# A change to a kernel

A Trainium2 kernel in raw Bass. Each change is traced through the code before it is run; then its result is given, and at the end why.

## The reference

~~~python
import numpy as np
import jax
import jax.numpy as jnp
def _softmax(x, axis=-1):
    return jax.nn.softmax(x, axis=axis)
def _gelu(x):
    return jax.nn.gelu(x, approximate=True)
def _silu(x):
    return jax.nn.silu(x)
def _sigmoid(x):
    return jax.nn.sigmoid(x)
def _layernorm(x, axis=-1, eps=1e-05):
    m = jnp.mean(x, axis=axis, keepdims=True)
    v = jnp.var(x, axis=axis, keepdims=True)
    return (x - m) / jnp.sqrt(v + eps)
def _scatter_add(tgt, idx, src, axis=0):
    return tgt.at[idx].add(src)
def _segment_sum(src, seg, n):
    return jax.ops.segment_sum(src, seg, n)
kernel_name = 'mk_cond_seq_d1_seqx_r8_de44b3'
def setup_inputs(seed: int=0):
    np.random.seed(seed)
    _w = jnp.asarray
    def _rec_inputs():
        import jax
        import jax.numpy as jnp
        _rk = jax.random.key(seed)
        x = -0.0003929 + 0.9999 * jax.random.normal(jax.random.fold_in(_rk, 1), (8, 128, 256), jnp.float32)
        _lenS = 128 - jax.random.randint(jax.random.fold_in(_rk, 7), (8,), 0, max(1, 128 // 4) + 1, jnp.int32)
        _lenS2 = 128 - jax.random.randint(jax.random.fold_in(_rk, 8), (8,), 0, max(1, 128 // 4) + 1, jnp.int32)
        pos_BxS = jnp.broadcast_to(jnp.arange(128, dtype=jnp.int32), (8, 128))
        cond_2048 = 0.00782532 + 1.00527 * jax.random.normal(jax.random.fold_in(_rk, 12), (8, 256), jnp.float32)
        return (x, pos_BxS, cond_2048)
    x, pos_BxS, cond_2048 = _rec_inputs()
    def _L0_cond_setup():
        import jax, jax.numpy as jnp
        import numpy as np
        HIDDEN, NQ, NKV, HD, INTER = (256, 8, 1, 32, 1024)
        B, S = (4, 256)
        EPS = 1e-06
        ROPE_BASE = 10000.0
        def ada_rms(x, t, w, tw):
            n = x * jax.lax.rsqrt(jnp.mean(jnp.square(x), axis=-1, keepdims=True) + EPS)
            scale = t @ tw.T
            return n * (w * (1.0 + scale))[:, None, :]
        def apply_rope(x, pos_ids):
            half = HD // 2
            inv_freq = 1.0 / ROPE_BASE ** (jnp.arange(0, HD, 2, dtype=jnp.float32) / HD)
            ang = pos_ids.astype(jnp.float32)[:, :, None] * inv_freq
            cos = jnp.concatenate([jnp.cos(ang), jnp.cos(ang)], axis=-1)[:, None]
            sin = jnp.concatenate([jnp.sin(ang), jnp.sin(ang)], axis=-1)[:, None]
            x1, x2 = (x[..., :half], x[..., half:])
            rot = jnp.concatenate([-x2, x1], axis=-1)
            return x * cos + rot * sin
        key = jax.random.key(seed)
        ks = jax.random.split(key, 12)
        f32 = jnp.float32
        inp = {'x': jax.random.normal(ks[0], (B, S, HIDDEN), f32), 'pos_ids': jnp.broadcast_to(jnp.arange(S, dtype=jnp.int32), (B, S)), 'time_emb': jax.random.normal(ks[1], (B, HIDDEN), f32), 'ln1_w': jnp.ones((HIDDEN,), f32), 'ln1_tw': jax.random.normal(ks[2], (HIDDEN, HIDDEN), f32) * 0.02, 'ln2_w': jnp.ones((HIDDEN,), f32), 'ln2_tw': jax.random.normal(ks[3], (HIDDEN, HIDDEN), f32) * 0.02, 'Wq': jax.random.normal(ks[4], (NQ * HD, HIDDEN), f32) * 0.02, 'Wk': jax.random.normal(ks[5], (NKV * HD, HIDDEN), f32) * 0.02, 'Wv': jax.random.normal(ks[6], (NKV * HD, HIDDEN), f32) * 0.02, 'Wo': jax.random.normal(ks[7], (HIDDEN, NQ * HD), f32) * 0.02, 'Wg': jax.random.normal(ks[8], (INTER, HIDDEN), f32) * 0.02, 'Wu': jax.random.normal(ks[9], (INTER, HIDDEN), f32) * 0.02, 'Wd': jax.random.normal(ks[10], (HIDDEN, INTER), f32) * 0.02}
        return inp
    _L0_cond_all = _L0_cond_setup()
    _L0_cond_in = {k: v for k, v in _L0_cond_all.items() if k in ('ln1_w', 'ln1_tw', 'ln2_w', 'ln2_tw', 'Wq', 'Wk', 'Wv', 'Wo', 'Wg', 'Wu', 'Wd')}
    del _L0_cond_all
    return {'x': x, 'pos_BxS': pos_BxS, 'cond_2048': cond_2048, 'L0_cond_ln1_w': _L0_cond_in['ln1_w'], 'L0_cond_ln1_tw': _L0_cond_in['ln1_tw'], 'L0_cond_ln2_w': _L0_cond_in['ln2_w'], 'L0_cond_ln2_tw': _L0_cond_in['ln2_tw'], 'L0_cond_Wq': _L0_cond_in['Wq'], 'L0_cond_Wk': _L0_cond_in['Wk'], 'L0_cond_Wv': _L0_cond_in['Wv'], 'L0_cond_Wo': _L0_cond_in['Wo'], 'L0_cond_Wg': _L0_cond_in['Wg'], 'L0_cond_Wu': _L0_cond_in['Wu'], 'L0_cond_Wd': _L0_cond_in['Wd']}
def reference(x, pos_BxS, cond_2048, L0_cond_ln1_w, L0_cond_ln1_tw, L0_cond_ln2_w, L0_cond_ln2_tw, L0_cond_Wq, L0_cond_Wk, L0_cond_Wv, L0_cond_Wo, L0_cond_Wg, L0_cond_Wu, L0_cond_Wd):
    import jax
    import jax.numpy as jnp
    def _L0_cond_ref(x, pos_ids, time_emb, ln1_w, ln1_tw, ln2_w, ln2_tw, Wq, Wk, Wv, Wo, Wg, Wu, Wd):
        import jax, jax.numpy as jnp
        import numpy as np
        HIDDEN, NQ, NKV, HD, INTER = (256, 8, 1, 32, 1024)
        B, S = (4, 256)
        EPS = 1e-06
        ROPE_BASE = 10000.0
        def ada_rms(x, t, w, tw):
            n = x * jax.lax.rsqrt(jnp.mean(jnp.square(x), axis=-1, keepdims=True) + EPS)
            scale = t @ tw.T
            return n * (w * (1.0 + scale))[:, None, :]
        def apply_rope(x, pos_ids):
            half = HD // 2
            inv_freq = 1.0 / ROPE_BASE ** (jnp.arange(0, HD, 2, dtype=jnp.float32) / HD)
            ang = pos_ids.astype(jnp.float32)[:, :, None] * inv_freq
            cos = jnp.concatenate([jnp.cos(ang), jnp.cos(ang)], axis=-1)[:, None]
            sin = jnp.concatenate([jnp.sin(ang), jnp.sin(ang)], axis=-1)[:, None]
            x1, x2 = (x[..., :half], x[..., half:])
            rot = jnp.concatenate([-x2, x1], axis=-1)
            return x * cos + rot * sin
        b, s, _ = x.shape
        g = NQ // NKV
        res = x
        h = ada_rms(x, time_emb, ln1_w, ln1_tw)
        q = (h @ Wq.T).reshape(b, s, NQ, HD).transpose(0, 2, 1, 3)
        k = (h @ Wk.T).reshape(b, s, NKV, HD).transpose(0, 2, 1, 3)
        v = (h @ Wv.T).reshape(b, s, NKV, HD).transpose(0, 2, 1, 3)
        q = apply_rope(q, pos_ids)
        k = apply_rope(k, pos_ids)
        qg = q.reshape(b, NKV, g, s, HD)
        scores = jnp.einsum('bkgsd,bktd->bkgst', qg, k) / jnp.sqrt(jnp.float32(HD))
        attn = jax.nn.softmax(scores, axis=-1)
        ctx = jnp.einsum('bkgst,bktd->bkgsd', attn, v)
        ctx = ctx.reshape(b, NQ, s, HD).transpose(0, 2, 1, 3).reshape(b, s, NQ * HD)
        x = res + ctx @ Wo.T
        res = x
        h = ada_rms(x, time_emb, ln2_w, ln2_tw)
        mlp = jax.nn.silu(h @ Wg.T) * (h @ Wu.T) @ Wd.T
        return res + mlp
    x = _L0_cond_ref(x, pos_BxS, cond_2048, L0_cond_ln1_w, L0_cond_ln1_tw, L0_cond_ln2_w, L0_cond_ln2_tw, L0_cond_Wq, L0_cond_Wk, L0_cond_Wv, L0_cond_Wo, L0_cond_Wg, L0_cond_Wu, L0_cond_Wd)
    return x
_drawn_inputs = setup_inputs
def setup_inputs(seed=0):
    import zlib
    import numpy as np
    out = dict(_drawn_inputs(seed))
    spreads = {'L0_cond_ln1_w': (1.0, 0.6), 'L0_cond_ln2_w': (1.0, 0.6)}
    factors = {'cond_2048': 3.129,
     'L0_cond_ln1_tw': 8.0,
     'L0_cond_ln2_tw': 8.411,
     'L0_cond_Wq': 8.0,
     'L0_cond_Wk': 8.0,
     'L0_cond_Wv': 5.585,
     'L0_cond_Wo': 5.607,
     'L0_cond_Wg': 2.953,
     'L0_cond_Wu': 2.68,
     'L0_cond_Wd': 2.681}
    for name, (base, spread) in spreads.items():
        noise = np.random.default_rng([zlib.crc32(name.encode()), seed]).standard_normal(out[name].shape)
        drawn = base * np.exp(spread * noise) if base else spread * noise
        out[name] = jnp.asarray(drawn.astype(out[name].dtype))
    for name, factor in factors.items():
        out[name] = (out[name] * factor).astype(out[name].dtype)
    return out
~~~

## The kernel

This version passes the check below. Parts that the changes do not touch are left out, as marked.

~~~python
from contextlib import ExitStack
import numpy as np
import concourse.bass as bass
from concourse import mybir
F32 = mybir.dt.float32
F32R = mybir.dt.float32r
I32 = mybir.dt.int32
ALU = mybir.AluOpType
ACT = mybir.ActivationFunctionType
AX = mybir.AxisListType
P = 128
B, S, D = 8, 128, 256
HEADS, HD = 8, 32
INTER = 1024
EPS = 1e-6
ROPE_BASE = 10000.0
T = B * S
KT = D // P
QKV = HEADS * HD + 2 * HD
NR = HEADS + 1
HALF = HD // 2
PAIRS = B // 2
HT = T // 2
HB = B // 2
IT = INTER // P
WIDE = 512
SCALE = float(np.float32(1.0) / np.sqrt(np.float32(HD)))
TWO_PI = 2.0 * np.pi
def _cut(x, bits):
    e = np.floor(np.log2(x)) - (bits - 1)
    return float(np.floor(x / 2.0 ** e) * 2.0 ** e)
# ... lines 32 to 34 left out
ROUND = 1.5 * 2.0 ** 23
COARSE = 256.0
PI_LOW = float(np.nextafter(np.float32(np.pi), np.float32(0)))
C_COND, C_LN1, C_LN2, C_FREQ = 0, KT * B, KT * B + KT, KT * B + 2 * KT
C_SMALL = C_FREQ + HALF
C_IDENT, C_MASK, C_SEL = 0, P, P + HEADS
C_CONST = C_SEL + 2 * P
CHUNKS = 1 + 3 * (IT // 2)
W_RING = 6
WARM_UPS = (9, 7, 2)
STACK = 3
KD = STACK * HD
QK_RING = 4
TAB_STEPS = 13
ACT_WEIGHTS = (2, 1, 1, 0, 0, 1, 0, 2)
POOL_WEIGHTS = (1, 1, 1, 0, 0, 0, 0, 1)
SIN_TABLE = "trig_and_small"
MROWS = 2 * 2 * HEADS
assert KD + MROWS == P
def block_program(nc, smalls, pos, x_t, tw1, tw2, wqkv, weights, consts, out_t):
    with ExitStack() as ctx:
        def sb(name, shape, dt=F32):
            return ctx.enter_context(nc.sbuf_tensor(name, shape, dt))
        def sem(name):
            return ctx.enter_context(nc.semaphore(name))
# ... lines 60 to 67 left out
        w_h = sb("w_h", [P, CHUNKS, WIDE], F32R)
        w_l = sb("w_l", [P, CHUNKS, WIDE], F32R)
        ones = sb("ones", [P, P])
        eps = sb("eps", [P, 1])
        gain1 = sb("gain1", [P, KT, B])
        gain2 = sb("gain2", [P, KT, B])
        norm = sb("norm", [P, KT, HT])
        norm_h = sb("norm_h", [P, KT, T], F32R)
        norm_l = sb("norm_l", [P, KT, T], F32R)
        square = sb("square", [P, KT, HT])
        angle = sb("angle", [P, B, HALF])
        turns = sb("turns", [P, B, HALF])
        wrap = sb("wrap", [P, 2, B, HALF])
        trig = sb("trig", [P, 3, B, HALF])
        rms_ln = sb("rms_ln", [P, B])
        rstd1 = sb("rstd1", [P, B])
        by_cos = sb("by_cos", [P, NR, HD])
        by_sin = sb("by_sin", [P, NR, HD])
        turned = sb("turned", [P, 2, NR, HD])
        parts = sb("parts", [P, 2, NR, STACK, HD], F32R)
# ... lines 88 to 104 left out
        def bank(name):
            return ctx.enter_context(nc.psum_tensor(name, [P, WIDE], F32))
        a_ring = [bank(f"a_ring{i}") for i in range(2)]
        v_ring = [bank(f"v_ring{i}") for i in range(2)]
        s_ring = [bank(f"s_ring{i}") for i in range(2)]
        qkv_bank = bank("qkv_bank")
        pv_bank = bank("pv_bank")
        ld_small, ld_pos, ld_tw1, ld_tw2 = sem("ld_small"), sem("ld_pos"), sem("ld_tw1"), sem("ld_tw2")
        ld_x = [sem(f"ld_x{i}") for i in range(PAIRS)]
        ld_wqkv, ld_const = sem("ld_wqkv"), sem("ld_const")
        ld_w = [sem(f"ld_w{i}") for i in range(W_RING)]
        ones_ready, eps_ready, sel_ready = sem("ones_ready"), sem("eps_ready"), sem("sel_ready")
        scale1_done, scale2_done, gain1_ready, gain2_ready = sem("scale1_done"), sem("scale2_done"), sem("gain1_ready"), sem("gain2_ready")
        tab_step = sem("tab_step")
        trig_ready, table_ready = sem("trig_ready"), sem("table_ready")
        sq_ready, ss_done, ln1_ready, rstd1_ready = sem("sq_ready"), sem("ss_done"), sem("ln1_ready"), sem("rstd1_ready")
        xg_ready, xh_ready, xl_ready = sem("xg_ready"), sem("xh_ready"), sem("xl_ready")
        xg_late_ready, xl_late_ready = sem("xg_late_ready"), sem("xl_late_ready")
        wqkvh_ready, wqkvl_ready = sem("wqkvh_ready"), sem("wqkvl_ready")
        wh_ready, wl_ready = sem("wh_ready"), sem("wl_ready")
        qkv_done, qkv_read = sem("qkv_done"), sem("qkv_read")
        rope_step = sem("rope_step")
        turned_ready, hi_ready, lo_ready = sem("turned_ready"), sem("hi_ready"), sem("lo_ready")
        lo0_ready = sem("lo0_ready")
        a_full, a_free = sem("a_full"), sem("a_free")
        v_full, v_free = sem("v_full"), sem("v_free")
        top_hi, top_ready, rows_ready, top_t_ready = sem("top_hi"), sem("top_ready"), sem("rows_ready"), sem("top_t_ready")
        s_full, s_free = sem("s_full"), sem("s_free")
        pv_done, sumln_ready, suminv_ready, ctxn_ready, ctxh_ready, ctxl_ready = (
            sem("pv_done"), sem("sumln_ready"), sem("suminv_ready"), sem("ctxn_ready"), sem("ctxh_ready"), sem("ctxl_ready"))
        wo1_done, x2_ready = sem("wo1_done"), sem("x2_ready")
        sq2_ready, xg2_ready, rstd2_ready = sem("sq2_ready"), sem("xg2_ready"), sem("rstd2_ready")
        h2_ready, h2h_ready, h2l_ready = sem("h2_ready"), sem("h2h_ready"), sem("h2l_ready")
        acth_ready, actl_ready = sem("acth_ready"), sem("actl_ready")
        down_done = sem("down_done")
        down0_done = sem("down0_done")
        y_ready, stored = sem("y_ready"), sem("stored")
        ident = const[:, C_IDENT:C_IDENT + P]
        def toks(b, n=1):
            return slice(b * S, (b + n) * S)
        def half(h):
            return slice(h * HT, (h + 1) * HT)
        def gate_chunk(i):
            return 1 + 3 * (i // 2)
        def qkv_of(b):
            return {1: s_ring[1], 2: s_ring[0]}.get(b, qkv_bank)
        def pv_of(b):
            return qkv_bank if b >= B - 3 and b % 2 else pv_bank
        A_ORDER, V_ORDER = [], []
# ... lines 154 to 166 left out
        A_AT = {k: n for n, k in enumerate(A_ORDER)}
        V_AT = {k: n for n, k in enumerate(V_ORDER)}
# ... lines 169 to 191 left out
        def _(pe):
            def a_slot(key):
                n = A_AT[key]
                if n >= 2:
                    pe.wait_ge(a_free, n - 1)
                return a_ring[n % 2]
            def v_slot(key):
                n = V_AT[key]
                if n >= 2:
                    pe.wait_ge(v_free, n - 1)
                return v_ring[n % 2]
            def three_pass(dst, pairs, first=True, last=True):
                terms = [t for wh, wl, xh, xl in pairs for t in ((wh, xh), (wh, xl), (wl, xh))]
                for n, (w, d) in enumerate(terms):
                    mm = pe.matmul(dst, w, d, start=first and n == 0, stop=last and n == len(terms) - 1)
                return mm
# ... lines 208 to 256 left out
            def scores_t(b, g):
                pe.wait_ge(rows_ready, 2 * b + g + 1)
                n = 2 * b + g
                if n >= 2:
                    pe.wait_ge(s_free, n - 1)
                elif n == 0:
                    pe.wait_ge(qkv_read, 3)
                dst = s_ring[n % 2][:, :]
                heads = slice(4 * g, 4 * g + 4)
                pe.matmul(dst, k_t[:, b % QK_RING, :], q_t[:, b % QK_RING, heads, :].rearrange("p h t -> p (h t)"),
                          start=True, stop=True).then_inc(s_full, 1)
            def values(b):
                pe.wait_ge(s_free, 2 * b + 2)
                if b == B - 3:
                    pe.wait_ge(qkv_read, B)
                elif b >= 1:
                    pe.wait_ge(ctxn_ready, b if b < B - 3 else b - 1)
                for n, w in enumerate((v[:, b, :], ones[:, 0:HD])):
                    for t in range(KT):
                        for j in range(4):
                            at = n * KT * S + t * S
                            mm = pe.matmul(pv_of(b)[HD * j:HD * (j + 1), at:at + S], w, prob[:, b % 2, 4 * t + j, :],
                                           start=True, stop=True, tile_position=(0, HD * j))
                mm.then_inc(pv_done, 1)
            def out_project(h, m):
                pe.wait_ge(wl_ready, 1)
                pe.wait_ge(ctxh_ready, HB * (h + 1))
                pe.wait_ge(ctxl_ready, HB * (h + 1))
                dst = pv_of(B - 2 + m) if h else v_slot(("wo", h, m))
                cols = [slice(k * D + m * P, k * D + (m + 1) * P) for k in range(KT)]
                three_pass(dst[:, :], [(w_h[:, 0, cols[k]], w_l[:, 0, cols[k]], ctx_h[:, k, half(h)], ctx_l[:, k, half(h)])
                                       for k in range(KT)]).then_inc(wo1_done if h else v_full, 1)
            def sum_squares(h):
                dst = a_slot(("ss", h))
                for k in range(KT):
                    pe.wait_ge(sq2_ready, KT * h + k + 1)
                    mm = pe.matmul(dst[:, :], ones[:, :], square[:, k, :], start=k == 0, stop=k == KT - 1)
                mm.then_inc(a_full, 1)
            def gate_up(h, i):
                if i == 0:
                    pe.wait_ge(h2h_ready, KT * (h + 1))
                    pe.wait_ge(h2l_ready, KT * (h + 1))
                pe.wait_ge(wl_ready, gate_chunk(i) + 2)
                for slot, key, n, full in ((a_slot, "g", gate_chunk(i), a_full), (v_slot, "u", gate_chunk(i) + 1, v_full)):
                    dst = slot((key, h, i))
                    cols = [slice(k * 2 * P + i % 2 * P, k * 2 * P + i % 2 * P + P) for k in range(KT)]
                    three_pass(dst[:, :], [(w_h[:, n, cols[k]], w_l[:, n, cols[k]], norm_h[:, k, half(h)], norm_l[:, k, half(h)])
                                           for k in range(KT)]).then_inc(full, 1)
            def down(h, i):
                n = h * IT + i
                chunk = gate_chunk(i) + 2
                pe.wait_ge(wl_ready, chunk + 1)
                pe.wait_ge(actl_ready, n + 1)
                if i == 0 and h == 0:
                    pe.wait_ge(s_free, 2 * B)
                if i == 0 and h == 1:
                    pe.wait_ge(y_ready, KT)
                for m in range(KT):
                    r = slice(i % 2 * D + m * P, i % 2 * D + (m + 1) * P)
                    mm = three_pass(s_ring[m][:, :], [(w_h[:, chunk, r], w_l[:, chunk, r], act_h[:, n % 3, :], act_l[:, n % 3, :])],
                                    first=i == 0, last=i == IT - 1)
                    if m == 0 and i == IT - 1:
                        mm.then_inc(down0_done, 1)
                mm.then_inc(down_done, 1)
            def warm_up(n):
                for _ in range(n):
                    pe.matmul(s_ring[0][:, 0:P], ones[:, :], ones[:, :], start=True, stop=True)
            def first_squares(p):
                pe.wait_ge(sq_ready, p + 1)
                for b in range(2):
                    for k in range(KT):
                        mm = pe.matmul(pv_bank[:, 2 * p + b:2 * p + b + 1], square[:, k, toks(2 * (p % 2) + b)], ones[:, 0:1],
                                       start=k == 0, stop=k == KT - 1)
                mm.then_inc(ss_done, 1)
            pe.wait_ge(ones_ready, 1)
            warm_up(WARM_UPS[0])
            pe.wait_ge(ld_small, 16)
# ... lines 334 to 371 left out
                    values(s - 3)
                if s < B - 2:
                    scores(s, 1)
            turn_top(PAIRS - 1)
            out_project(0, 0)
            scores_t(B - 3, 0)
            out_project(0, 1)
            scores_t(B - 3, 1)
            scores_t(B - 2, 0)
            scores_t(B - 2, 1)
            sum_squares(0)
            values(B - 3)
            values(B - 2)
            scores_t(B - 1, 0)
            scores_t(B - 1, 1)
            gate_up(0, 0)
            values(B - 1)
            gate_up(0, 1)
            out_project(1, 0)
            out_project(1, 1)
            for h in range(2):
                for i in range(IT):
                    if h == 1 or i >= 2:
                        gate_up(h, i)
                    if i >= 2:
                        down(h, i - 2)
                    if h == 0 and i == 4:
                        sum_squares(1)
                down(h, IT - 2)
                down(h, IT - 1)
        @block.scalar
        def _(act_e):
            act_e.dma_start(pos_i[:, :], pos).then_inc(ld_pos, 16)
            def copy(dst, src):
                return nc.scalar.activation(dst, src, ACT.Copy)
            def cut_x(p):
                if p < 2:
                    act_e.wait_ge(xg_ready, p + 1)
                else:
                    act_e.wait_ge(xg_late_ready, p - 1)
                copy(norm_h[:, :, toks(2 * p, 2)], norm[:, :, toks(2 * (p % 2), 2)]).then_inc(xh_ready, 1)
            def square_x(p):
                act_e.wait_ge(ld_x[p], 16)
                if p >= 2:
                    act_e.wait_ge(ss_done, p - 1)
                nc.scalar.activation(square[:, :, toks(2 * (p % 2), 2)], x[:, :, toks(2 * p, 2)], ACT.Square).then_inc(sq_ready, 1)
            def cut_weight(n):
                act_e.wait_ge(ld_w[n % W_RING], 16 * (n // W_RING + 1))
                copy(w_h[:, n, :], w_s[:, n % W_RING, :]).then_inc(wh_ready, 1)
            def take(key):
                n = A_AT[key]
                act_e.wait_ge(a_full, n + 1)
                return a_ring[n % 2]
            def take_key(b):
                if b >= QK_RING:
                    act_e.wait_ge(s_full, 2 * (b - QK_RING) + 2)
                src = take(("k", b))
                copy(k_t[0:KD, b % QK_RING, :], src[0:KD, 0:S]).then_inc(a_free, 1)
            def take_queries(b, g):
                src = take(("q", b, g))
                copy(q_t[0:KD, b % QK_RING, 4 * g:4 * g + 4, :],
                     src[0:KD, :].rearrange("p (h t) -> p h t", h=4)).then_inc(a_free, 1)
# ... lines 434 to 438 left out
            def exps(b, g):
                if b >= 2 and g == 0:
                    act_e.wait_ge(pv_done, b - 1)
                n = 2 * b + g
                act_e.wait_ge(s_full, n + 1)
                nc.scalar.activation(prob[:, b % 2, 4 * g:4 * g + 4, :], s_ring[n % 2][:, :].rearrange("p (h t) -> p h t", h=4),
                                     ACT.Exp, scale=SCALE).then_inc(s_free, 1)
            def invert_sums(b):
                act_e.wait_ge(pv_done, b + 1)
                if b >= 1:
                    act_e.wait_ge(suminv_ready, b)
                nc.scalar.activation(sum_ln[:, :], pv_of(b)[:, KT * S:2 * KT * S], ACT.Ln).then_inc(sumln_ready, 1)
                act_e.wait_ge(sumln_ready, b + 1)
                if b >= 2:
                    act_e.wait_ge(ctxn_ready, b - 1)
                nc.scalar.activation(sum_inv[:, b % 2, :], sum_ln[:, :], ACT.Exp, scale=-1.0).then_inc(suminv_ready, 1)
            def cut_ctx(b):
                act_e.wait_ge(ctxn_ready, b + 1)
                copy(ctx_h[:, :, toks(b)], ctx_n[:, b % 2, :, :]).then_inc(ctxh_ready, 1)
            def square_x2(h, m):
                if h:
                    act_e.wait_ge(a_full, A_AT[("ss", 0)] + 1)
                    act_e.wait_ge(x2_ready, m + 1)
                else:
                    act_e.wait_ge(ss_done, PAIRS)
                    act_e.wait_ge(v_free, V_AT[("wo", 0, m)] + 1)
                nc.scalar.activation(square[:, m, :], x[:, m, half(h)], ACT.Square).then_inc(sq2_ready, 1)
            def root2(h):
                src = take(("ss", h))
                if h:
                    act_e.wait_ge(h2_ready, KT * h)
                nc.scalar.activation(rstd2[:, :], src[:, :], ACT.Ln, scale=1.0 / D, bias=eps[:, 0:1]).then_inc(a_free, 1)
                act_e.wait_ge(a_free, A_AT[("ss", h)] + 1)
                nc.scalar.activation(rstd2[:, :], rstd2[:, :], ACT.Exp, scale=-0.5).then_inc(rstd2_ready, 1)
            def cut_h2(h):
                for k in range(KT):
                    act_e.wait_ge(h2_ready, KT * h + k + 1)
                    copy(norm_h[:, k, half(h)], norm[:, k, :]).then_inc(h2h_ready, 1)
# ... lines 477 to 509 left out
            for s in range(B):
# ... lines 511 to 530 left out
                if s == 1:
# ... lines 532 to 534 left out
                    for r in range(0, QK_RING, 2):
                        copy(k_t[KD:P, r:r + 2, :], const[KD:P, C_SEL:C_SEL + 2 * P].rearrange("p (b n) -> p b n", b=2)).then_inc(sel_ready, 1)
                if s == 2:
                    root1(3)
                cut_weights(ACT_WEIGHTS[s])
            invert_sums(B - 4)
            take_top(PAIRS - 1)
            exps(B - 3, 0)
            square_x2(0, 0)
            exps(B - 3, 1)
            square_x2(0, 1)
            exps(B - 2, 0)
            cut_ctx(B - 4)
            exps(B - 2, 1)
            root2(0)
            invert_sums(B - 3)
            cut_h2(0)
            exps(B - 1, 0)
            exps(B - 1, 1)
            cut_ctx(B - 3)
            invert_sums(B - 2)
            cut_ctx(B - 2)
            invert_sums(B - 1)
            cut_ctx(B - 1)
            for h in range(2):
                for i in range(IT):
                    silu(h, i)
                    if h == 0 and i < 3:
                        cut_weights(2)
                    if h == 0 and i == 2:
                        square_x2(1, 0)
                        square_x2(1, 1)
                    if h == 0 and i == 4:
                        root2(1)
                        cut_h2(1)
        @block.vector
        def _(dve):
            ve = nc.vector
            table = [0]
            def tab(ins):
                table[0] += 1
                ins.then_inc(tab_step, 1)
                dve.wait_ge(tab_step, table[0])
            def count_turns(count_scale):
                tab(ve.tensor_scalar(turns[:, :, :], angle[:, :, :], count_scale, ROUND, ALU.mult, ALU.add))
                tab(ve.tensor_scalar(turns[:, :, :], turns[:, :, :], -ROUND, None, ALU.add))
            def take_turns(unit):
                for part in (PI_1, PI_2, PI_3):
                    tab(ve.scalar_tensor_tensor(out=angle[:, :, :], in0=turns[:, :, :], scalar=-part * unit,
                                                in1=angle[:, :, :], op0=ALU.mult, op1=ALU.add))
            def gain(scale, c_ln, dst, done, ready):
                dve.wait_ge(done, 1)
                for k in range(KT):
                    ve.tensor_scalar(dst[:, k, :], scale[:, k * B:(k + 1) * B], 1.0, small[:, c_ln + k:c_ln + k + 1],
                                     ALU.add, ALU.mult).then_inc(ready, 1)
            def gain_x(p):
                r = toks(2 * p, 2)
                dve.wait_ge(ld_x[p], 16)
                dve.wait_ge(gain1_ready, KT)
                ve.tensor_tensor(norm[:, :, toks(2 * (p % 2), 2)].rearrange("p k (b t) -> p k b t", b=2),
                                 x[:, :, r].rearrange("p k (b t) -> p k b t", b=2),
                                 gain1[:, :, 2 * p:2 * p + 2].unsqueeze(3).to_broadcast([P, KT, 2, S]),
                                 ALU.mult).then_inc(xg_ready, 1)
            def rest_x(p):
                r = toks(2 * p, 2)
                dve.wait_ge(xh_ready, p + 1)
                ve.tensor_tensor(norm_l[:, :, r], norm[:, :, toks(2 * (p % 2), 2)], norm_h[:, :, r].bitcast(F32), ALU.subtract).then_inc(xl_ready, 1)
            def rotate(b):
                s = b % 2
                dve.wait_ge(qkv_done, b + 1)
                if b >= 2:
                    if b >= 3:
                        dve.wait_ge(lo_ready, 2 * (b - 2))
                    dve.wait_ge(a_full, A_AT[("q", b - 2, 1)] + 1)
                bank_b = qkv_of(b)
                src = bank_b[:, 0:NR * HD].rearrange("p (h a d) -> p h a d", h=NR, a=2)
                if b == 0:
                    dve.wait_ge(trig_ready, 2)
                ve.tensor_tensor(by_cos[:, :, :].rearrange("p h (a d) -> p h a d", a=2), src,
                                 trig[:, 1, b, :].unsqueeze(1).unsqueeze(1).to_broadcast([P, NR, 2, HALF]),
                                 ALU.mult).then_inc(rope_step, 1)
                dve.wait_ge(rstd1_ready, b // 2 + 1)
                for a, sine in ((0, 2), (1, 0)):
                    ve.scalar_tensor_tensor(out=by_sin[:, :, :].rearrange("p h (a d) -> p h a d", a=2)[:, :, a, :], in0=src[:, :, 1 - a, :],
                                            scalar=rstd1[:, b:b + 1], in1=trig[:, sine, b, :].unsqueeze(1).to_broadcast([P, NR, HALF]),
                                            op0=ALU.mult, op1=ALU.mult).then_inc(rope_step, 1)
                ve.tensor_scalar(v[:, b, :], bank_b[:, NR * HD:QKV], rstd1[:, b:b + 1], None, ALU.mult).then_inc(qkv_read, 1)
                dve.wait_ge(rope_step, 3 * (b + 1))
                ve.scalar_tensor_tensor(out=turned[:, s, :, :], in0=by_cos[:, :, :], scalar=rstd1[:, b:b + 1], in1=by_sin[:, :, :],
                                        op0=ALU.mult, op1=ALU.add).then_inc(turned_ready, 1)
                dve.wait_ge(turned_ready, b + 1)
                ve.tensor_copy(parts[:, s, HEADS, 0:2, :],
                               turned[:, s, HEADS, :].unsqueeze(1).to_broadcast([P, 2, HD])).then_inc(hi_ready, 1)
                ve.tensor_copy(parts[:, s, 0:HEADS, 0:STACK:2, :],
                               turned[:, s, 0:HEADS, :].unsqueeze(2).to_broadcast([P, HEADS, 2, HD])).then_inc(hi_ready, 1)
            def rest_turned0():
                for n, (heads, lo) in enumerate(((slice(HEADS, NR), 2), (slice(0, HEADS), 1))):
                    dve.wait_ge(hi_ready, n + 1)
                    ve.tensor_tensor(parts[:, 0, heads, lo, :], turned[:, 0, heads, :],
                                     parts[:, 0, heads, 0, :].bitcast(F32), ALU.subtract).then_inc(lo0_ready, 1)
            def maxima(b, g):
                n = V_AT[("s1", b, g)]
                dve.wait_ge(v_full, n + 1)
                if g == 0 and b >= 4:
                    dve.wait_ge(top_ready, b // 2 - 1)
                ve.tensor_reduce(top[:, b // 2 % 2, b % 2, 4 * g:4 * g + 4],
                                 v_ring[n % 2][:, :].rearrange("p (h k) -> p h k", h=4), AX.X, ALU.max).then_inc(v_free, 1)
            def cut_top(p):
                dve.wait_ge(v_free, V_AT[("s1", 2 * p + 1, 1)] + 1)
                if p >= 2:
                    dve.wait_ge(a_full, A_AT[("top", p - 2)] + 1)
                ve.tensor_copy(top_parts[:, p % 2, 0, :, :], top[:, p % 2, :, :]).then_inc(top_hi, 1)
                dve.wait_ge(top_hi, p + 1)
                ve.tensor_tensor(top_parts[:, p % 2, 1, :, :], top[:, p % 2, :, :],
                                 top_parts[:, p % 2, 0, :, :].bitcast(F32), ALU.subtract).then_inc(top_ready, 1)
            def norm_ctx(b):
                dve.wait_ge(suminv_ready, b + 1)
                if b >= 2:
                    dve.wait_ge(ctxh_ready, b - 1)
                    dve.wait_ge(ctxl_ready, b - 1)
                ve.tensor_tensor(ctx_n[:, b % 2, :, :].rearrange("p k t -> p (k t)"), pv_of(b)[:, 0:KT * S],
                                 sum_inv[:, b % 2, :], ALU.mult).then_inc(ctxn_ready, 1)
            def residual1(h, m):
                if h:
                    dve.wait_ge(wo1_done, m + 1)
                    src, done = pv_of(B - 2 + m), x2_ready
                else:
                    n = V_AT[("wo", 0, m)]
                    dve.wait_ge(v_full, n + 1)
                    src, done = v_ring[n % 2], v_free
                ve.tensor_tensor(x[:, m, half(h)], src[:, :], x[:, m, half(h)], ALU.add).then_inc(done, 1)
            def scale_h2(h):
                dve.wait_ge(rstd2_ready, h + 1)
                for k in range(KT):
                    dve.wait_ge(xg2_ready, KT * h + k + 1)
                    ve.tensor_tensor(norm[:, k, :], norm[:, k, :], rstd2[:, :], ALU.mult).then_inc(h2_ready, 1)
            def rest_h2(h):
                for k in range(KT):
                    dve.wait_ge(h2h_ready, KT * h + k + 1)
                    ve.tensor_tensor(norm_l[:, k, half(h)], norm[:, k, :], norm_h[:, k, half(h)].bitcast(F32),
                                     ALU.subtract).then_inc(h2l_ready, 1)
# ... lines 676 to 706 left out
            gain_x(0)
            ve.tensor_scalar(turns[:, :, :], angle[:, :, :], float(np.pi / 2), -TWO_PI, ALU.is_gt, ALU.mult).then_inc(table_ready, 1)
            tab(ve.tensor_scalar(wrap[:, 0, :, :], angle[:, :, :], PI_LOW, -PI_LOW, ALU.min, ALU.max))
            dve.wait_ge(table_ready, 1)
            ve.scalar_tensor_tensor(out=angle[:, :, :], in0=angle[:, :, :], scalar=float(np.pi / 2), in1=turns[:, :, :],
                                    op0=ALU.add, op1=ALU.add).then_inc(table_ready, 1)
            dve.wait_ge(table_ready, 2)
            tab(ve.tensor_scalar(wrap[:, 1, :, :], angle[:, :, :], PI_LOW, -PI_LOW, ALU.min, ALU.max))
# ... lines 715 to 724 left out
                    rotate(s + 1)
                maxima(s, 0)
                maxima(s, 1)
                if s % 2:
                    cut_top(s // 2)
            norm_ctx(B - 4)
            residual1(0, 0)
            residual1(0, 1)
            scale_h2(0)
            norm_ctx(B - 3)
            rest_h2(0)
            norm_ctx(B - 2)
            norm_ctx(B - 1)
            for h in range(2):
                for i in range(IT):
                    activate(h, i)
                    if h == 0 and i == 1:
                        residual1(1, 0)
                        residual1(1, 1)
                    if h == 0 and i == 4:
# ... lines 745 to 748 left out
        def _(pool):
            gp = nc.gpsimd
            gp.memset(ones[:, :], 1.0).then_inc(ones_ready, 1)
            def rest_weight(n):
                pool.wait_ge(wh_ready, n + 1)
                gp.tensor_tensor(w_l[:, n, :], w_s[:, n % W_RING, :], w_h[:, n, :].bitcast(F32), ALU.subtract).then_inc(wl_ready, 1)
            def gain_x(p):
                r = toks(2 * p, 2)
                pool.wait_ge(ld_x[p], 16)
                pool.wait_ge(gain1_ready, KT)
                pool.wait_ge(xh_ready, p - 1)
                if p == 2:
                    pool.wait_ge(xl_ready, 1)
                else:
                    pool.wait_ge(xl_late_ready, 1)
                gp.tensor_tensor(norm[:, :, toks(2 * (p % 2), 2)].rearrange("p k (b t) -> p k b t", b=2),
                                 x[:, :, r].rearrange("p k (b t) -> p k b t", b=2),
                                 gain1[:, :, 2 * p:2 * p + 2].unsqueeze(3).to_broadcast([P, KT, 2, S]),
                                 ALU.mult).then_inc(xg_late_ready, 1)
            def rest_x(p):
                r = toks(2 * p, 2)
                pool.wait_ge(xh_ready, p + 1)
                gp.tensor_tensor(norm_l[:, :, r], norm[:, :, toks(2 * (p % 2), 2)], norm_h[:, :, r].bitcast(F32), ALU.subtract).then_inc(xl_late_ready, 1)
            def rest_turned(b):
                if b >= 2:
                    pool.wait_ge(a_full, A_AT[("q", b - 2, 1)] + 1)
                for n, (heads, lo) in enumerate(((slice(HEADS, NR), 2), (slice(0, HEADS), 1))):
                    pool.wait_ge(hi_ready, 2 * b + n + 1)
                    gp.tensor_tensor(parts[:, b % 2, heads, lo, :], turned[:, b % 2, heads, :],
                                     parts[:, b % 2, heads, 0, :].bitcast(F32), ALU.subtract).then_inc(lo_ready, 1)
            def spread_top(b, last):
                p = b // 2
                pool.wait_ge(*last)
                pool.wait_ge(a_free, A_AT[("top", p)] + 1)
                if b >= QK_RING:
                    pool.wait_ge(s_full, 2 * (b - QK_RING) + 2)
                for g in range(2):
                    heads = slice(4 * g, 4 * g + 4)
                    gp.tensor_tensor(q_t[KD:P, b % QK_RING, heads, :], top_t[KD:P, p % 2, :].unsqueeze(1).to_broadcast([MROWS, 4, S]),
                                     const[KD:P, C_MASK + 4 * g:C_MASK + 4 * g + 4].unsqueeze(2).to_broadcast([MROWS, 4, S]),
                                     ALU.mult).then_inc(rows_ready, 1)
                pool.wait_ge(rows_ready, 2 * b + 2)
            def rest_ctx(b):
                pool.wait_ge(ctxh_ready, b + 1)
                gp.tensor_tensor(ctx_l[:, :, toks(b)], ctx_n[:, b % 2, :, :], ctx_h[:, :, toks(b)].bitcast(F32),
                                 ALU.subtract).then_inc(ctxl_ready, 1)
            def gain_x2(h):
                if h:
                    pool.wait_ge(h2l_ready, KT)
                for k in range(KT):
                    if h:
                        pool.wait_ge(x2_ready, k + 1)
                    else:
                        pool.wait_ge(v_free, V_AT[("wo", 0, k)] + 1)
                    gp.tensor_tensor(norm[:, k, :].rearrange("p (b t) -> p b t", b=HB), x[:, k, half(h)].rearrange("p (b t) -> p b t", b=HB),
                                     gain2[:, k, HB * h:HB * (h + 1)].unsqueeze(2).to_broadcast([P, HB, S]),
                                     ALU.mult).then_inc(xg2_ready, 1)
            pool.wait_ge(wqkvh_ready, 1)
            gp.tensor_tensor(wqkv_l[:, :, :], wqkv_s[:, :, :], wqkv_h[:, :, :].bitcast(F32), ALU.subtract).then_inc(wqkvl_ready, 1)
            gain_x(2)
            rest_x(1)
            gain_x(3)
            chunk = 0
            for s in range(B):
                if s == 2:
                    pool.wait_ge(ld_const, 16)
                if s == B - 1:
                    rest_ctx(s - 4)
                    last = (ctxl_ready, s - 3)
                if s >= 2 and s % 2:
                    spread_top(s - 2, last)
                if s + 1 < B:
                    rest_turned(s + 1)
                    last = (lo_ready, 2 * (s + 1))
                if s >= 2 and s % 2 == 0:
                    spread_top(s - 2, last)
                if s < 2:
                    rest_x(s + 2)
                if 4 <= s < B - 1:
                    rest_ctx(s - 4)
                    last = (ctxl_ready, s - 3)
                for _ in range(POOL_WEIGHTS[s]):
                    rest_weight(chunk)
                    chunk += 1
                    last = (wl_ready, chunk)
            spread_top(B - 2, last)
            pool.wait_ge(gain2_ready, KT)
            gain_x2(0)
            spread_top(B - 1, (xg2_ready, KT))
            for b in range(B - 4, B - 1):
                rest_ctx(b)
            for n in range(chunk, chunk + 2):
                rest_weight(n)
            rest_ctx(B - 1)
            for n in range(chunk + 2, CHUNKS):
                rest_weight(n)
            gain_x2(1)
def kernel(x, pos_BxS, cond_2048, L0_cond_ln1_w, L0_cond_ln1_tw, L0_cond_ln2_w, L0_cond_ln2_tw,
           L0_cond_Wq, L0_cond_Wk, L0_cond_Wv, L0_cond_Wo, L0_cond_Wg, L0_cond_Wu, L0_cond_Wd):
    import concourse.bacc as _bacc
    from concourse import mybir as _mybir
    from concourse.bass_utils import run_bass_kernel_spmd as _run
    def rows(a):
        a = np.asarray(a)
        return a.reshape(KT, P, -1).transpose(1, 0, 2).reshape(P, -1)
    def turned(a):
        return np.ascontiguousarray(np.asarray(a).T)
    freq = (np.float32(1.0) / np.float32(ROPE_BASE) ** (np.arange(0, HD, 2, dtype=np.float32) / np.float32(HD))).astype(np.float32)
    const = np.zeros((P, C_CONST), np.float32)
    const[:, C_IDENT:C_IDENT + P] = np.eye(P, dtype=np.float32)
    for r in range(MROWS):
        const[KD + r, C_MASK + r % HEADS] = -1.0
        b = r // HEADS % 2
        const[KD + r, C_SEL + b * P:C_SEL + (b + 1) * P] = 1.0
    w_gate, w_up, w_down = rows(turned(L0_cond_Wg)), rows(turned(L0_cond_Wu)), np.asarray(L0_cond_Wd).T
    chunks = [rows(turned(L0_cond_Wo))]
    for c in range(IT // 2):
        for w in (w_gate, w_up):
            chunks.append(w.reshape(P, KT, INTER)[:, :, 2 * P * c:2 * P * (c + 1)].reshape(P, WIDE))
        chunks.append(w_down[2 * P * c:2 * P * (c + 1)].reshape(2, P, D).transpose(1, 0, 2).reshape(P, WIDE))
    arrays = {
        "smalls": np.concatenate([rows(turned(cond_2048)), rows(np.asarray(L0_cond_ln1_w)[:, None]),
                                  rows(np.asarray(L0_cond_ln2_w)[:, None]), np.broadcast_to(freq, (P, HALF))], axis=1),
        "pos": turned(pos_BxS),
        "x_t": turned(np.asarray(x).reshape(T, D)),
        "tw1": turned(L0_cond_ln1_tw),
        "tw2": turned(L0_cond_ln2_tw),
        "wqkv": np.concatenate([turned(L0_cond_Wq), turned(L0_cond_Wk), turned(L0_cond_Wv)], axis=1),
        "weights": np.stack(chunks, axis=1),
        "consts": const,
    }
    nc = _bacc.Bacc("TRN2", target_bir_lowering=False, num_devices=1)
    feeds, args = {}, []
    for name, a in arrays.items():
        a = np.ascontiguousarray(a)
        feeds[f"in_{name}"] = a
        args.append(nc.dram_tensor(f"in_{name}", a.shape, _mybir.dt.from_np(a.dtype), kind="ExternalInput").ap())
    out = nc.dram_tensor("out_t", (D, T), _mybir.dt.float32, kind="ExternalOutput").ap()
    block_program(nc, *args, out)
    r = _run(nc, [feeds], core_ids=[0])
    return np.ascontiguousarray(np.asarray(r.results[0]["out_t"]).T).reshape(B, S, D)
~~~

## The check

Each version is built for the chip and then run in the instruction-level simulator with its race detector on. The run must end, and the outputs must be finite and agree with the reference within bounds. A version can fail by a data race, a semaphore race, a deadlock, NaN or inf, wrong values, a read of memory that it has not written, or a refusal by the build. The simulator fills memory that was never written with NaN and refuses most reads of bytes that still belong to an earlier tile. The race detector takes semaphore waits and drains, with what follows from them, as order. Queue order serves between TensorE's matmuls and transposes, except in the row-tile case below; on another engine it does not order a compute instruction's write after an earlier compute instruction's read, whatever the distance. It also counts as data races, when nothing orders them, two engines on one PSUM bank and 32-partition quadrant, reads included; two matmuls from different row tiles of one tiling mode into one bank and quadrant; and two Pool instructions in which different Q7 cores both read or both write the same 16 partitions, the cores being counted from each operand's start partition. A wait on an engine's compute instruction covers its earlier compute instructions. Most reads of SBUF or PSUM bytes last written under another tensor's name are refused, padding included.

## Change 1, to the kernel above

~~~diff
--- before.py
+++ after.py
@@ -47,7 +47,7 @@
 QK_RING = 4
 TAB_STEPS = 13
 ACT_WEIGHTS = (2, 1, 1, 0, 0, 1, 0, 2)
-POOL_WEIGHTS = (1, 1, 1, 0, 0, 0, 0, 1)
+POOL_WEIGHTS = (1, 1, 0, 0, 0, 0, 0, 1)
 SIN_TABLE = "trig_and_small"
 MROWS = 2 * 2 * HEADS
 assert KD + MROWS == P
@@ -75,6 +75,8 @@
         norm_h = sb("norm_h", [P, KT, T], F32R)
         norm_l = sb("norm_l", [P, KT, T], F32R)
         square = sb("square", [P, KT, HT])
+        square_h, square_l = sb("square_h", [P, HT], F32R), sb("square_l", [P, HT], F32R)
+        ones_r = sb("ones_r", [P, P], F32R)
         angle = sb("angle", [P, B, HALF])
         turns = sb("turns", [P, B, HALF])
         wrap = sb("wrap", [P, 2, B, HALF])
@@ -114,6 +116,7 @@
         ld_wqkv, ld_const = sem("ld_wqkv"), sem("ld_const")
         ld_w = [sem(f"ld_w{i}") for i in range(W_RING)]
         ones_ready, eps_ready, sel_ready = sem("ones_ready"), sem("eps_ready"), sem("sel_ready")
+        onesr_ready = sem("onesr_ready")
         scale1_done, scale2_done, gain1_ready, gain2_ready = sem("scale1_done"), sem("scale2_done"), sem("gain1_ready"), sem("gain2_ready")
         tab_step = sem("tab_step")
         trig_ready, table_ready = sem("trig_ready"), sem("table_ready")
@@ -134,6 +137,7 @@
             sem("pv_done"), sem("sumln_ready"), sem("suminv_ready"), sem("ctxn_ready"), sem("ctxh_ready"), sem("ctxl_ready"))
         wo1_done, x2_ready = sem("wo1_done"), sem("x2_ready")
         sq2_ready, xg2_ready, rstd2_ready = sem("sq2_ready"), sem("xg2_ready"), sem("rstd2_ready")
+        sq2sum_ready, sq2h_ready, sq2l_ready = sem("sq2sum_ready"), sem("sq2h_ready"), sem("sq2l_ready")
         h2_ready, h2h_ready, h2l_ready = sem("h2_ready"), sem("h2h_ready"), sem("h2l_ready")
         acth_ready, actl_ready = sem("acth_ready"), sem("actl_ready")
         down_done = sem("down_done")
@@ -286,22 +290,31 @@
                 cols = [slice(k * D + m * P, k * D + (m + 1) * P) for k in range(KT)]
                 three_pass(dst[:, :], [(w_h[:, 0, cols[k]], w_l[:, 0, cols[k]], ctx_h[:, k, half(h)], ctx_l[:, k, half(h)])
                                        for k in range(KT)]).then_inc(wo1_done if h else v_full, 1)
-            def sum_squares(h):
-                dst = a_slot(("ss", h))
+            def sum_squares():
+                dst = a_slot(("ss", 0))
                 for k in range(KT):
-                    pe.wait_ge(sq2_ready, KT * h + k + 1)
+                    pe.wait_ge(sq2_ready, k + 1)
                     mm = pe.matmul(dst[:, :], ones[:, :], square[:, k, :], start=k == 0, stop=k == KT - 1)
                 mm.then_inc(a_full, 1)
+            def sum_squares_cut():
+                pe.wait_ge(onesr_ready, 1)
+                pe.wait_ge(sq2h_ready, 1)
+                pe.wait_ge(sq2l_ready, 1)
+                dst = a_slot(("ss", 1))
+                pe.matmul(dst[:, :], ones_r[:, :], square_h[:, :], start=True, stop=False)
+                pe.matmul(dst[:, :], ones_r[:, :], square_l[:, :], start=False, stop=True).then_inc(a_full, 1)
             def gate_up(h, i):
-                if i == 0:
-                    pe.wait_ge(h2h_ready, KT * (h + 1))
-                    pe.wait_ge(h2l_ready, KT * (h + 1))
                 pe.wait_ge(wl_ready, gate_chunk(i) + 2)
                 for slot, key, n, full in ((a_slot, "g", gate_chunk(i), a_full), (v_slot, "u", gate_chunk(i) + 1, v_full)):
                     dst = slot((key, h, i))
                     cols = [slice(k * 2 * P + i % 2 * P, k * 2 * P + i % 2 * P + P) for k in range(KT)]
-                    three_pass(dst[:, :], [(w_h[:, n, cols[k]], w_l[:, n, cols[k]], norm_h[:, k, half(h)], norm_l[:, k, half(h)])
-                                           for k in range(KT)]).then_inc(full, 1)
+                    for k in range(KT):
+                        if i == 0 and key == "g":
+                            pe.wait_ge(h2h_ready, KT * h + k + 1)
+                            pe.wait_ge(h2l_ready, KT * h + k + 1)
+                        mm = three_pass(dst[:, :], [(w_h[:, n, cols[k]], w_l[:, n, cols[k]], norm_h[:, k, half(h)], norm_l[:, k, half(h)])],
+                                        first=k == 0, last=k == KT - 1)
+                    mm.then_inc(full, 1)
             def down(h, i):
                 n = h * IT + i
                 chunk = gate_chunk(i) + 2
@@ -378,8 +391,8 @@
             out_project(0, 1)
             scores_t(B - 3, 1)
             scores_t(B - 2, 0)
+            sum_squares()
             scores_t(B - 2, 1)
-            sum_squares(0)
             values(B - 3)
             values(B - 2)
             scores_t(B - 1, 0)
@@ -396,7 +409,7 @@
                     if i >= 2:
                         down(h, i - 2)
                     if h == 0 and i == 4:
-                        sum_squares(1)
+                        sum_squares_cut()
                 down(h, IT - 2)
                 down(h, IT - 1)
         @block.scalar
@@ -547,8 +560,8 @@
             cut_ctx(B - 4)
             exps(B - 2, 1)
             root2(0)
+            cut_h2(0)
             invert_sums(B - 3)
-            cut_h2(0)
             exps(B - 1, 0)
             exps(B - 1, 1)
             cut_ctx(B - 3)
@@ -564,6 +577,10 @@
                     if h == 0 and i == 2:
                         square_x2(1, 0)
                         square_x2(1, 1)
+                        act_e.wait_ge(ones_ready, 1)
+                        copy(ones_r[:, :], ones[:, :]).then_inc(onesr_ready, 1)
+                        act_e.wait_ge(sq2sum_ready, 1)
+                        copy(square_h[:, :], square[:, 0, :]).then_inc(sq2h_ready, 1)
                     if h == 0 and i == 4:
                         root2(1)
                         cut_h2(1)
@@ -613,25 +630,23 @@
                 ve.tensor_tensor(by_cos[:, :, :].rearrange("p h (a d) -> p h a d", a=2), src,
                                  trig[:, 1, b, :].unsqueeze(1).unsqueeze(1).to_broadcast([P, NR, 2, HALF]),
                                  ALU.mult).then_inc(rope_step, 1)
+                for a, sine in ((0, 2), (1, 0)):
+                    ve.tensor_tensor(by_sin[:, :, :].rearrange("p h (a d) -> p h a d", a=2)[:, :, a, :], src[:, :, 1 - a, :],
+                                     trig[:, sine, b, :].unsqueeze(1).to_broadcast([P, NR, HALF]), ALU.mult).then_inc(rope_step, 1)
+                dve.wait_ge(rope_step, 3 * (b + 1))
+                ve.tensor_tensor(turned[:, s, :, :], by_cos[:, :, :], by_sin[:, :, :], ALU.add).then_inc(turned_ready, 1)
                 dve.wait_ge(rstd1_ready, b // 2 + 1)
-                for a, sine in ((0, 2), (1, 0)):
-                    ve.scalar_tensor_tensor(out=by_sin[:, :, :].rearrange("p h (a d) -> p h a d", a=2)[:, :, a, :], in0=src[:, :, 1 - a, :],
-                                            scalar=rstd1[:, b:b + 1], in1=trig[:, sine, b, :].unsqueeze(1).to_broadcast([P, NR, HALF]),
-                                            op0=ALU.mult, op1=ALU.mult).then_inc(rope_step, 1)
                 ve.tensor_scalar(v[:, b, :], bank_b[:, NR * HD:QKV], rstd1[:, b:b + 1], None, ALU.mult).then_inc(qkv_read, 1)
-                dve.wait_ge(rope_step, 3 * (b + 1))
-                ve.scalar_tensor_tensor(out=turned[:, s, :, :], in0=by_cos[:, :, :], scalar=rstd1[:, b:b + 1], in1=by_sin[:, :, :],
-                                        op0=ALU.mult, op1=ALU.add).then_inc(turned_ready, 1)
                 dve.wait_ge(turned_ready, b + 1)
-                ve.tensor_copy(parts[:, s, HEADS, 0:2, :],
-                               turned[:, s, HEADS, :].unsqueeze(1).to_broadcast([P, 2, HD])).then_inc(hi_ready, 1)
-                ve.tensor_copy(parts[:, s, 0:HEADS, 0:STACK:2, :],
-                               turned[:, s, 0:HEADS, :].unsqueeze(2).to_broadcast([P, HEADS, 2, HD])).then_inc(hi_ready, 1)
+                ve.tensor_scalar(parts[:, s, HEADS, 0:2, :], turned[:, s, HEADS, :].unsqueeze(1).to_broadcast([P, 2, HD]),
+                                 rstd1[:, b:b + 1], None, ALU.mult).then_inc(hi_ready, 1)
+                ve.tensor_scalar(parts[:, s, 0:HEADS, 0:STACK:2, :], turned[:, s, 0:HEADS, :].unsqueeze(2).to_broadcast([P, HEADS, 2, HD]),
+                                 rstd1[:, b:b + 1], None, ALU.mult).then_inc(hi_ready, 1)
             def rest_turned0():
                 for n, (heads, lo) in enumerate(((slice(HEADS, NR), 2), (slice(0, HEADS), 1))):
                     dve.wait_ge(hi_ready, n + 1)
-                    ve.tensor_tensor(parts[:, 0, heads, lo, :], turned[:, 0, heads, :],
-                                     parts[:, 0, heads, 0, :].bitcast(F32), ALU.subtract).then_inc(lo0_ready, 1)
+                    ve.scalar_tensor_tensor(out=parts[:, 0, heads, lo, :], in0=turned[:, 0, heads, :], scalar=rstd1[:, 0:1],
+                                            in1=parts[:, 0, heads, 0, :].bitcast(F32), op0=ALU.mult, op1=ALU.subtract).then_inc(lo0_ready, 1)
             def maxima(b, g):
                 n = V_AT[("s1", b, g)]
                 dve.wait_ge(v_full, n + 1)
@@ -731,8 +746,8 @@
             residual1(0, 0)
             residual1(0, 1)
             scale_h2(0)
+            rest_h2(0)
             norm_ctx(B - 3)
-            rest_h2(0)
             norm_ctx(B - 2)
             norm_ctx(B - 1)
             for h in range(2):
@@ -805,6 +820,12 @@
                                      ALU.mult).then_inc(xg2_ready, 1)
             pool.wait_ge(wqkvh_ready, 1)
             gp.tensor_tensor(wqkv_l[:, :, :], wqkv_s[:, :, :], wqkv_h[:, :, :].bitcast(F32), ALU.subtract).then_inc(wqkvl_ready, 1)
+            def add_squares2():
+                pool.wait_ge(sq2_ready, 2 * KT)
+                gp.tensor_tensor(square[:, 0, :], square[:, 0, :], square[:, 1, :], ALU.add).then_inc(sq2sum_ready, 1)
+            def rest_squares2():
+                pool.wait_ge(sq2h_ready, 1)
+                gp.tensor_tensor(square_l[:, :], square[:, 0, :], square_h[:, :].bitcast(F32), ALU.subtract).then_inc(sq2l_ready, 1)
             gain_x(2)
             rest_x(1)
             gain_x(3)
@@ -815,12 +836,10 @@
                 if s == B - 1:
                     rest_ctx(s - 4)
                     last = (ctxl_ready, s - 3)
-                if s >= 2 and s % 2:
-                    spread_top(s - 2, last)
                 if s + 1 < B:
                     rest_turned(s + 1)
                     last = (lo_ready, 2 * (s + 1))
-                if s >= 2 and s % 2 == 0:
+                if s >= 2:
                     spread_top(s - 2, last)
                 if s < 2:
                     rest_x(s + 2)
@@ -837,12 +856,14 @@
             spread_top(B - 1, (xg2_ready, KT))
             for b in range(B - 4, B - 1):
                 rest_ctx(b)
-            for n in range(chunk, chunk + 2):
+            for n in range(chunk, chunk + 3):
                 rest_weight(n)
             rest_ctx(B - 1)
-            for n in range(chunk + 2, CHUNKS):
+            for n in range(chunk + 3, CHUNKS):
                 rest_weight(n)
+            add_squares2()
             gain_x2(1)
+            rest_squares2()
 def kernel(x, pos_BxS, cond_2048, L0_cond_ln1_w, L0_cond_ln1_tw, L0_cond_ln2_w, L0_cond_ln2_tw,
            L0_cond_Wq, L0_cond_Wk, L0_cond_Wv, L0_cond_Wo, L0_cond_Wg, L0_cond_Wu, L0_cond_Wd):
     import concourse.bacc as _bacc
~~~

### Trace

1. The diff, hunk by hunk:
- `POOL_WEIGHTS` drops the entry at s = 2, so its sum goes from 4 to 3.
- New SBUF: `square_h`, `square_l` (2 KiB per partition each) and `ones_r` (512 bytes).
- New semaphores: `onesr_ready`, `sq2sum_ready`, `sq2h_ready`, `sq2l_ready`.
- PE: `sum_squares()` covers half 0 only, `sum_squares_cut()` does half 1 with float32r, and `gate_up` waits per k. `sum_squares()` moves before `scores_t(B - 2, 1)`.
- ACT: `cut_h2(0)` moves before `invert_sums(B - 3)`; two copies are added at h = 0, i = 2.
- DVE: `rotate` leaves `rstd1` out of `by_sin` and `turned` and applies it in the two writes to `parts`. `rest_turned0` multiplies by `rstd1[:, 0:1]`. `rest_h2(0)` moves up.
- Pool: `add_squares2` and `rest_squares2` are added, `spread_top` moves after `rest_turned` on odd s, and the tail weights are split at chunk + 3.

2. Weight counts. Pool now does chunks 0, 1 and 2 at s = 0, 1, 7, then 3, 4, 5 in the tail, then `rest_ctx(7)`, then 6 to 12. ACT cuts 2+1+1+1+2 = 7 chunks in the loop and 6 more at i = 0, 1, 2, giving CHUNKS = 13. `rest_weight(5)` needs `wh_ready` 6, which the s = 7 cuts give. `gate_up(0, 0)` and `gate_up(0, 1)` both need `wl_ready` 3, met before `rest_ctx(7)`. Refills of the six-slot ring are issued in unseen lines; the first reuse of slot 0, by chunk 6, needs only chunk 0's remainder, produced at s = 0. No cycle appears.

3. Can the moved half-0 work deadlock? `sum_squares()` needs `sq2_ready` 1 and 2. ACT issues `square_x2(0, 0)` and `square_x2(0, 1)` around `exps(B - 3, 1)`, before `exps(B - 2, 0)`. The latter uses `scores_t(B - 2, 0)`, already issued by PE. `exps(B - 2, 1)` waits for `scores_t(B - 2, 1)`, right after `sum_squares()`. Then `root2(0)` feeds `scale_h2(0)`, whose `xg2_ready` comes from `gain_x2(0)`, itself behind `spread_top(6)` only. `cut_h2(0)` then waits for `h2_ready` and DVE's `rest_h2(0)` for `h2h_ready`, with neither needing `invert_sums(5)`. This order can proceed.

4. `gate_up` at i = 0 waits for `h2h_ready` and `h2l_ready` at KT*h + k + 1: 1 and 2 for h = 0, 3 and 4 for h = 1. The matmul group keeps `start` on the first term of k = 0 and `stop` on the last of k = 1, and the increment sits on that last matmul. The "u" pass follows on the same queue, so the earlier waits serve it.

5. Half-1 squares. ACT writes `square[:, m, :]` after `a_full` for ("ss", 0), hence after PE read the old contents. Pool adds in place after `sq2_ready` 4; ACT's copy to `square_h` waits for `sq2sum_ready` 1; Pool's subtraction waits for `sq2h_ready` 1, which implies its own addition completed. PE waits for `onesr_ready`, `sq2h_ready` and `sq2l_ready`. `ones_r` is written by ACT after `ones_ready`. The operands are both float32r and 512 columns fit a bank.

Does ACT stall at i = 2? Its wait for `sq2sum_ready` needs Pool past chunk 12, and `cut_weights(2)` for chunks 11 and 12 precedes that wait. `gain_x2(1)` needs `h2l_ready` 2 and `x2_ready`; both come without ACT moving on. No cycle.

6. `spread_top` on odd s, for example s = 3: `rest_turned(4)` runs, `last = (lo_ready, 8)`, and `spread_top(1, last)` waits on it, so instructions starting at partitions 0 and 96 are separated by a completion wait. The function ends with `pool.wait_ge(rows_ready, 2 * b + 2)`. At s = 7 there is no `rest_turned`; `last` is `(ctxl_ready, 4)`. Whether PE's order on odd s puts the projection of s + 1 ahead of the score matmuls of s - 2 sits in left-out lines and stays open.

7. DVE hazards in `rotate(b)`. `by_cos` and the two `by_sin` writes give three `rope_step` increments; `dve.wait_ge(rope_step, 3 * (b + 1))` precedes the addition. `turned_ready` b + 1 is awaited before `turned` is read, and ends the reads of `by_cos` and `by_sin` before the next rotation. `rstd1_ready` b // 2 + 1 is awaited before all three uses of `rstd1`. The PSUM reads precede the `v` instruction that carries `qkv_read`, so that semaphore still covers them. Overwriting `turned` still follows the waits on `lo_ready` and on `a_full` of b - 2. No race is introduced.

8. Now the arithmetic. Formerly `turned` = by_cos * rstd1 + by_sin, with `rstd1` already inside `by_sin`. Now `turned` = by_cos + by_sin, without `rstd1`, and `parts` high is turned * rstd1 rounded to float32r. The remainder must therefore be turned * rstd1 - high. For b = 0, `rest_turned0` does this: `scalar=rstd1[:, 0:1]`, `op0=ALU.mult, op1=ALU.subtract`.

Who makes the remainder for b = 1 to 7? Pool's `rest_turned(s + 1)` for s = 0 to 6. Its body is untouched: `gp.tensor_tensor(parts[:, b % 2, heads, lo, :], turned[:, b % 2, heads, :], parts[:, b % 2, heads, 0, :].bitcast(F32), ALU.subtract)`. It subtracts the scaled high part from the unscaled `turned`.

9. Size of the error. The remainder becomes about turned * (1 - rstd1) instead of a rounding residue. Keys store high, high, low and queries high, low, high, so the stacked product is qh·kh + ql·kh + qh·kl. With high = r·u and low = (1 - r)·u this is (r_q + r_k - r_q·r_k) u_q·u_k, where r_q·r_k u_q·u_k is wanted. `rstd1` per token comes from the mean square of 256 near-unit normals, spread about 4 percent around 1. The scores are thus off by several percent, differing between keys. With `Wq` and `Wk` at 0.16 and gains enlarged by `cond_2048` and `ln1_tw`, scores run into the hundreds, so the largest key can change. Seven of eight batches receive wrong attention.

10. Could it become non-finite instead? The maxima appear to come from scores over the same stacked `q_t` and `k_t`, though `scores` is left out; the subtraction then keeps the exponentials bounded. The spreads are finite either way.

11. Weighing: the printed waits show no new race or cycle, and the new operands look legal. The left-out PE ordering is the remaining doubt. The missing `rstd1` factor in Pool's `rest_turned` is certain on every schedule, so the run is expected to end with finite outputs that disagree with the reference.

Verdict before the run: it gives wrong values (chance of passing: 3 in 100).

### Result

The version gave wrong values.

~~~text
output 0 (8, 128, 256): relative error 5.743e-01 (under 2e-2 is asked for); farthest at (4, 45, 140): -715.3884887695312 for 133.06686401367188
~~~

## Trying a fix

Steps 8 and 9 found this fault. The relative error 5.743e-01, farthest at (4, 45, 140) with -715.388 for 133.067, lies in batch 4, one of those served by Pool's `rest_turned`. The remainder there needs `turned` times `rstd1` before the subtraction, as in `rest_turned0`.

~~~diff
--- before.py
+++ after.py
@@ -118,4 +118,5 @@
         ones_ready, eps_ready, sel_ready = sem("ones_ready"), sem("eps_ready"), sem("sel_ready")
         onesr_ready = sem("onesr_ready")
+        scaled_ready = sem("scaled_ready")
         scale1_done, scale2_done, gain1_ready, gain2_ready = sem("scale1_done"), sem("scale2_done"), sem("gain1_ready"), sem("gain2_ready")
         tab_step = sem("tab_step")
@@ -790,4 +791,8 @@
                 for n, (heads, lo) in enumerate(((slice(HEADS, NR), 2), (slice(0, HEADS), 1))):
                     pool.wait_ge(hi_ready, 2 * b + n + 1)
+                    gp.tensor_tensor(turned[:, b % 2, heads, :], turned[:, b % 2, heads, :],
+                                     rstd1[:, b:b + 1].unsqueeze(2).to_broadcast([P, heads.stop - heads.start, HD]),
+                                     ALU.mult).then_inc(scaled_ready, 1)
+                    pool.wait_ge(scaled_ready, 2 * b + n - 1)
                     gp.tensor_tensor(parts[:, b % 2, heads, lo, :], turned[:, b % 2, heads, :],
                                      parts[:, b % 2, heads, 0, :].bitcast(F32), ALU.subtract).then_inc(lo_ready, 1)
~~~

Pool scales each part of `turned` in place before subtracting, so high and remainder add up to the scaled value for b = 1 to 7. `hi_ready` puts the write after the DVE read of that part, `lo_ready` still guards reuse, and `scaled_ready` counts 1 to 14. New risks are the double broadcast of one `rstd1` column and one more semaphore. These look small. Chance of passing: 87 in 100.

The patched version passed the check.

The run confirms that the missing `rstd1` factor in Pool's `rest_turned` caused the wrong values; the patched version was not run on a chip. The patch cures the fault and lets `rotate` still write `turned` unscaled; Pool scales it in place afterwards. It costs two more Pool instructions and two waits for each of b = 1 to 7, ahead of each subtraction. Scaling `turned` on DVE before both writes to `parts` would be another place to mend.

## Why change 1 failed

The rule is the code's own arithmetic: a remainder must be taken from the same value that was rounded into the high part. In the earlier passing kernel the Pool lines were right because `turned` already carried `rstd1` when both parts were formed from it. No ordering is involved, so by the code a chip would compute the same wrong remainder (not run).

The trace in hindsight. The forecast was right, for the right cause. Step 8 decided it by following the readers of `turned` to Pool, and the algebra of step 9 holds.

Step 3 is false where it says `gain_x2(0)` is "itself behind `spread_top(6)` only": `pool.wait_ge(gain2_ready, KT)` and, per k, the `v_free` wait for ("wo", 0, k) also stand before it. Its conclusion is unaffected.

The "hundreds" in step 9 is an estimate, and step 10 leans on the left-out `scores`. The doubt in step 6 about PE's order on odd s is settled for the simulator: the patched version keeps the moved `spread_top`, the cut squares and the reordered half-0 work, and it passed.

To carry over. When a scale factor is moved from a shared intermediate into its consumers, list every reader of that intermediate on every engine; here the split's remainder for seven of eight batches is formed on Pool, in lines the diff does not touch.
